# A change to a kernel

A Trainium2 kernel in raw Bass. Each change is traced through the code before it is run; then its result is given, and at the end why.

## The inputs

From the reference program:

~~~python
kernel_name = 'mk_lm_tower_d1_tok_ids1024_r4_c0cdb6'
~~~

The reference program's inputs, by name, type and shape:

~~~text
x: int32 [4, 1024]
L0_tok_coeff_weight: float32 [50257, 4]
L0_tok_base_embed_weight: float32 [4, 256]
L0_tok_lang_bias: float32 [4, 256]
L0_attn_Wv: float32 [256, 256]
L0_attn_bv: float32 [256]
L0_attn_Wo: float32 [256, 256]
L0_attn_bo: float32 [256]
L0_ffn_moe_router: float32 [256, 8]
L0_ffn_moe_w13: float32 [8, 256, 1024]
L0_ffn_moe_w2: float32 [8, 512, 256]
~~~

## The kernel

This version passes the check below. Parts that the changes do not touch are left out, as marked.

~~~python
import math
from contextlib import ExitStack
import concourse.bass as bass
from concourse import mybir
F32 = mybir.dt.float32
BF16 = mybir.dt.bfloat16
F16 = mybir.dt.float16
I32 = mybir.dt.int32
U32 = mybir.dt.uint32
ALU = mybir.AluOpType
ACT = mybir.ActivationFunctionType
X = mybir.AxisListType.X
ds = bass.ds
P = 128
NBATCH, S, D = 4, 1024, 256
T = NBATCH * S
NT = T // P
KT = S // P
H = 16
DK = D // H
NB = 4
NA = NB + 1
E, FF = 8, 512
PART = 32
NSPLIT = 6
HG = H // 4
XR0 = 64
XC0 = XR0 + NA
XROWS = XC0 + NB
QROWS = XROWS + NA * NA
# ... lines 31 to 33 left out
ETILES = 2 * T // P + E
# ... lines 35 to 38 left out
DE = D + E
SLOTS = T // P
# ... lines 41 to 43 left out
WIDE, BUFS, RING = 3, 2, 4
EARLY = 3
GROUPS = NBATCH * HG
GITEMS = 4 * 2 * KT
GQUADS = GITEMS // 4
ITEMS = GROUPS * GITEMS
# ... lines 50 to 56 left out
class Carve:
    def __init__(self, room):
        self.room, self.at = room, 0
    def __call__(self, name, shape, dt=F32):
# ... lines 61 to 63 left out
        view = self.room[0:shape[0], self.at:self.at + words]
        self.at += -(-words // 8) * 8
        assert self.at <= self.room.shape[1], (name, self.at, self.room.shape)
# ... lines 67 to 76 left out
        self.eng, self.sem, self.n = eng, sem, 0
# ... lines 78 to 81 left out
def attention(g, ins, out, sem, tmp, early, late, initial):
    PS, w13, w2 = g.PS, ins["w13"], ins["w2"]
    wo_s = g.shared[:, EARLY * 4 * D + RING * WIDE * 512:].rearrange("p (c d) -> p c d", c=2)
    base_s, lb_s, cst_s = early("base_s", [NB, D]), early("lb_s", [NB, D]), early("cst_s", [NB, D])
    bt, bc, msum = g.bt_ext[:, 0:D], early("bc", [NB, D]), early("msum", [NB, 2])
    wvT_s, bc_bc = early("wvT_s", [P, 2, D]), early("bc_bc", [P, 2, NB, NB])
    m5T, bv_s = early("m5T", [P, 2, NA]), early("bv_s", [P, 2])
    rep, kmov, m5_rows = early("rep", [P, 2, PART]), early("kmov", [P, 2, H, PART]), early("m5_rows", [P, 2, PART])
# ... lines 90 to 96 stand in the diff
    tmax, csum, tvar, tseed = late("tmax", [P, KT]), late("csum", [P, KT]), late("tvar", [P, KT]), late("tseed", [P, KT], I32)
    trstd, tt = late("trstd", [P, KT]), late("tt", [P, KT])
    kq = late("kq", [QROWS, H])
    z_c, xa = xtok[:, :, XC0:XROWS], xtok[:, :, XR0:XC0]
# ... lines 101 to 107 stand in the diff
    ak_mm, ak_copied, xq_copied = sem("ak_mm"), sem("ak_copied"), sem("xq_copied")
    own_mm, own_read, krb_ready = sem("own_mm"), sem("own_read"), sem("krb_ready")
    consts_ready, heads_in = sem("consts_ready"), sem("heads_in")
# ... lines 111 to 114 left out
    assert tmp.at >= XBUF * XW
    qf = tmp("qf", [P, 2, S], BF16)
    bo_wide, m_blk = tmp("bo_wide", [P, 2, H]), tmp("m_blk", [P, 2, 2, 2, NJ, NB])
# ... lines 118 to 121 left out
    z, z_blk = tmp("z", [P, 2, 4, NJ // 2, NB]), tmp("z_blk", [P, 2, 2, P])
    h1s, xn, rows = tmp("h1s", [P, 2, 2, DE]), tmp("xn", [P, 2, D]), tmp("rows", [P, 2, 2, XW], I32)
# ... lines 124 to 145 left out
    tmp.at = max(tmp.at, EXPERTS_ROOM)
# ... lines 147 to 149 left out
    u_mm, u_read, u_step, qf_ready = sem("u_mm"), sem("u_read"), sem("u_step"), sem("qf_ready")
# ... lines 151 to 156 left out
    rank_mm, rank_read, pos_ready = sem("rank_mm"), sem("rank_read"), sem("pos_ready")
# ... lines 158 to 163 left out
    blk_ready, pair_mm, pair_copied = sem("blk_ready"), sem("pair_mm"), sem("pair_copied")
# ... lines 165 to 172 left out
    pieces = []
    for e in range(E):
        for c in range(2):
# ... lines 176 to 181 stand in the diff
        piece = w_raw[:, n % WB, :]
        return piece if n < W13 else piece.rearrange("p (c d) -> p c d", c=4)
    def pieces_of(grp):
        return range(BESIDE * grp // GROUPS, BESIDE * (grp + 1) // GROUPS)
# ... lines 186 to 192 stand in the diff
    def tile_of(grp, kk):
        return KT * (grp // HG) + 2 * (grp % HG) + kk
    def sync(sp):
        out_rows = out[0:T].rearrange("(t p) d -> p t d", p=P)
# ... lines 197 to 209 left out
        def weights_and_keys():
# ... lines 211 to 213 left out
            for n in range(NB):
# ... lines 215 to 220 left out
            sp.dma_start(g.woT_s[:, :, 0:D], ins["woT"].rearrange("(c p) e -> p c e", p=P)).then_inc(later_in, 16)
            sp.dma_start(wo_s, ins["wo"].rearrange("(c p) d -> p c d", p=P)).then_inc(wo_in, 16)
            sp.wait_ge(kr_ready, 2)
# ... lines 224 to 231 stand in the diff
            sp.wait_ge(heads_ready, 1)
            for b in range(1, NBATCH):
                sp.dma_start(g.xT[0:XR0, S * b:S * b + S], g.xT[0:XR0, 0:S]).then_inc(heads_in, 16)
        if initial:
            weights_and_keys()
        for grp in range(GROUPS):
            for n in pieces_of(grp):
                load(n)
            if grp == 0:
                if initial:
# ... lines 242 to 250 left out
            load(n)
        store_x(GROUPS - 2)
        store_h(GROUPS - 1)
# ... lines 254 to 260 stand in the diff
    def tensor(pe):
        def query_product(grp, half):
            n, b, hg = 2 * grp + half, grp // HG, grp % HG
            if n >= 1:
                pe.wait_ge(u_read, n)
            if initial and half == 0 and grp == 1:
                pe.wait_ge(pair_copied, KT // 2)
            if initial and half == 0 and hg == 0:
# ... lines 269 to 272 left out
            pe.matmul(PS[:, UB, :], g.krb[:, b % 2, P * hg:P * hg + P],
                      g.xq[:, S * b + 512 * half:S * b + 512 * half + 512], start=True, stop=True).then_inc(u_mm, 1)
        def scores(u):
            if u >= BUFS:
# ... lines 277 to 283 stand in the diff
                r, k0 = slice(32 * slot, 32 * slot + 32), S * (grp // HG) + P * kt
                last = pe.matmul(PS[:, WIDE * (u % BUFS) + i, :], g.ak[r, k0:k0 + P],
                                 qf[r, grp % 2, 512 * c:512 * c + 512], start=True, stop=True)
            last.then_inc(scores_ready, 1)
        def sums(quad):
# ... lines 289 to 291 left out
            if initial and quad % (HG * GQUADS) == 0:
                pe.wait_ge(va_ready, grp // HG + 1)
            pe.wait_ge(exp_done, (4 * quad + 3) // WIDE + 1)
            for slot in range(4):
                last = pe.matmul(PS[32 * slot:32 * slot + 32, ACC, :], g.va[:, KT * (grp // HG) + kt, c, :],
                                 prob[:, (4 * quad + slot) % (RING * WIDE), :],
                                 start=kt == 0 and c == 0, stop=kt == KT - 1 and c == 1)
            last.then_inc(summed, 1)
        def fold(grp):
            pe.wait_ge(acc_copied, grp + 1)
            pe.wait_ge(u_read, min(2 * grp + 4, 2 * GROUPS))
            if grp >= 1:
# ... lines 304 to 309 stand in the diff
                pe.wait_ge(xT_copied, 2 * batch + 2)
            batch = preparing(grp, 2)
            if batch is not None:
# ... lines 313 to 323 left out
        def tile_rows(grp, kk):
            t = tile_of(grp, kk)
            if initial and grp == 0:
# ... lines 327 to 329 left out
            if initial and grp == HG:
# ... lines 331 to 335 left out
            pe.matmul(PS[:, UB, 0:DE], g.xT[0:XROWS, P * t:P * t + P], g.resid[:], start=True, stop=False)
            pe.matmul(PS[:, UB, 0:DE], z_blk[:, grp % 2, kk, :], g.pair[:, t % KT, :], start=False, stop=True).then_inc(h_mm, 1)
        def last_residuals():
            for kk in range(2):
                t = tile_of(LAST, kk)
                pe.matmul(PS[:, kk, 0:DE], g.xT[0:XROWS, P * t:P * t + P], g.resid[:], start=True, stop=False)
        def last_rows():
            pe.wait_ge(z_placed, LAST + 1)
            for kk in range(2):
                t = tile_of(LAST, kk)
                pe.matmul(PS[:, kk, 0:DE], z_blk[:, LAST % 2, kk, :], g.pair[:, t % KT, :], start=False, stop=True).then_inc(h_mm, 1)
# ... lines 347 to 352 left out
        def rank(grp):
            pe.wait_ge(chosen_ready, grp + 1)
            pe.wait_ge(u_read, min(2 * grp + 6, 2 * GROUPS))
            batch = preparing(grp + 1, 1)
            if batch is not None:
                pe.wait_ge(xT_copied, 2 * batch + 1)
            batch = preparing(grp + 1, 2)
            if batch is not None:
                pe.wait_ge(xq_copied, batch + 1)
            if initial and grp + 1 == GROUPS - HG:
                pe.wait_ge(flag_set, 1)
            pick = chosen[:].rearrange("p t e -> p (t e)")
            pe.matmul(PS[:, UB, TRI:TRI + 2 * E], g.tri_b[:], pick, start=True, stop=True)
            pe.matmul(PS[:, UB, TOT:TOT + 2 * E], g.ones_b[:], pick, start=True, stop=True).then_inc(rank_mm, 1)
        def pair_product(k):
# ... lines 368 to 375 stand in the diff
            last.then_inc(pair_mm, 1)
        def router_mean():
            pe.wait_ge(later_in, 64)
            pe.wait_ge(u_read, 2)
# ... lines 380 to 382 left out
        def router_products():
# ... lines 384 to 389 left out
            for k in range(2):
                last = pe.matmul(PS[0:NB, UB, 48:48 + E], g.bcT[:, k, :], rc[:, k, :], start=k == 0, stop=k == 1)
            last.then_inc(router_mm, 1)
        def bias_rows():
            pe.wait_ge(router_copied, 4)
            for c in range(2):
                pe.matmul(PS[0:H, UB, 64:64 + DE], g.m_rep[:, :, NB], g.woT_s[:, c, :], start=c == 0, stop=False)
            pe.matmul(PS[0:H, UB, 64:64 + D], g.ones[0:1, 0:H], g.bo_s[:], start=False, stop=False)
            for c in range(2):
                last = pe.matmul(PS[0:H, UB, 64 + D:64 + DE], bo_wide[:, c, :], rc[:, c, :], start=False, stop=c == 1)
# ... lines 400 to 405 left out
        def turn_keys(batch, bank):
            pe.wait_ge(ak_ready, batch + 1)
            for t in range(KT):
# ... lines 409 to 411 left out
        def own_scores(batch, bank):
            pe.wait_ge(xT_copied, 2 * batch + 2)
            for c in range(2):
                last = pe.matmul(PS[PART * c:PART * c + H, bank, :], kq[XR0:QROWS, :],
                                 g.xT[XR0:QROWS, S * batch + 512 * c:S * batch + 512 * c + 512], start=True, stop=True)
            last.then_inc(own_mm, 1)
        def weights_and_keys():
            pe.wait_ge(dve_out, BC)
            for c in range(2):
                last = pe.transpose(PS[:, 0, NB * c:NB * c + NB], bc[:, P * c:P * c + P], g.ident[0:NB, 0:NB])
            last.then_inc(pe_step, 1)
            pe.wait_ge(dve_out, BCT)
            pe.wait_ge(wv_in, 16)
            for c in range(2):
                for k in range(2):
                    last = pe.matmul(PS[:, 1, NB * c:NB * c + NB], wvT_s[:, k, P * c:P * c + P], g.bcT[:, k, :],
                                     start=k == 0, stop=k == 1)
            last.then_inc(pe_step, 1)
            pe.wait_ge(dve_out, PROD)
            for k in range(2):
                last = pe.matmul(PS[:, 3, 0:NB * NB], g.ones[:], bc_bc[:, k].rearrange("p m n -> p (m n)"),
                                 start=k == 0, stop=k == 1)
            last.then_inc(pe_step, 1)
            pe.wait_ge(dve_out, KMOV)
            for k in range(2):
                last = pe.matmul(PS[XR0:XC0, 4, :], m5T[:, k, :], kmov[:, k].rearrange("p h r -> p (h r)"),
                                 start=k == 0, stop=k == 1)
            last.then_inc(pe_step, 1)
            for k in range(2):
                last = pe.matmul(PS[0:PART, 6, :], m5_rows[:, k, :], kmov[:, k].rearrange("p h r -> p (h r)"),
                                 start=k == 0, stop=k == 1)
            last.then_inc(pe_step, 1)
            pe.wait_ge(dve_out, MMASK)
            for k in range(2):
                last = pe.matmul(PS[:, 5, 0:H * NA], mod_sel[:], mmask[:, k].rearrange("p h n -> p (h n)"),
                                 start=k == 0, stop=k == 1)
            last.then_inc(pe_step, 1)
# ... lines 449 to 451 left out
        def after(quad):
            grp, at = quad // GQUADS, quad % GQUADS
            if initial and grp == 0:
                if at == 0:
                    router_mean()
                if at == 1:
                    router_products()
                if at == 3:
                    bias_rows()
# ... lines 461 to 468 stand in the diff
                if at == f:
                    fold(grp - 1)
                if at == f + 1:
                    turn(grp - 1)
                if at in (f + 3, second):
                    tile_rows(grp - 1, int(at == second))
            if at in (f + 7, f + 9) and 1 <= grp < GROUPS - 1:
                query_product(grp + 1, int(at == f + 9))
            if at in (8, 10) and grp == 0:
                query_product(1, int(at == 10))
            ready = max(12, f + 10)
            if at == ready and preparing(grp, 1):
                pe.wait_ge(u_read, 2 * grp + 4)
                turn_tokens(preparing(grp, 1), 0, UB)
            if at == ready and preparing(grp, 2):
                pe.wait_ge(u_read, 2 * grp + 4)
                turn_keys(preparing(grp, 2), UB)
            if at == ready and initial and grp == GROUPS - HG:
                pe.wait_ge(u_read, 2 * grp + 4)
                worst_own()
            if at == (10 if grp == LAST else 14) and grp >= 1:
                rank(grp - 1)
            if at == 15 and preparing(grp, 1):
                pe.wait_ge(rank_read, grp)
                turn_tokens(preparing(grp, 1), 1, UB)
            if at == 15 and preparing(grp, 2):
                pe.wait_ge(rank_read, grp)
                own_scores(preparing(grp, 2), UB)
        def first_gap(grp):
            return next(at for at in (1, 2, 3) if gap_follows(GQUADS * grp + at))
        def gap_follows(quad):
            return quad % 3 == 2
        if initial:
# ... lines 502 to 505 left out
            pe.wait_ge(kq_in, 16 * NA)
            pe.wait_ge(kr_copied, 1)
# ... lines 508 to 542 left out
    def gpsimd(pool):
# ... lines 544 to 554 left out
        def gather(batch):
            for t in range(KT * batch, KT * batch + KT):
                pool.indirect_dma_start(g.cw[:, t, :], None, ins["coeff"],
                                        bass.IndirectOffsetOnAxis(g.xi[:, t:t + 1].bitcast(U32), 0)).then_inc(gathered[batch], 16)
        def values(batch):
            pool.wait_ge(xtok_ready, batch + 1)
            for c in range(2):
                last = pool.tensor_copy(g.va[:, KT * batch:KT * batch + KT, c, 8 * c:8 * c + NA], xa)
            last.then_inc(va_ready, 1)
        def constants():
            step = Chain(pool, pool_step)
            own_head = g.xT[0:H, 0:S]
            step(pool.memset(g.xT[0:XR0, 0:S], 0.0))
# ... lines 568 to 580 left out
            step(pool.iota(g.iota_i[:, 0:ECOLS], [[0, ECOLS // 2], [2 * P, 2]], 2 * T, 2))
            step(pool.tensor_copy(g.spare_row[:], g.iota_i[:, 0:ECOLS]))
            step(pool.iota(g.pair_no[:], [[2 * P, NT], [1, 2]], 0, 2))
            step(pool.memset(g.blank[:], 4 * T))
            pool.sem_inc(consts_ready, 1)
        if initial:
# ... lines 587 to 595 left out
            gather(3)
            constants()
        pool.memset(z_blk[:], 0.0).then_inc(blk_zeroed, 1)
# ... lines 599 to 605 stand in the diff
            if initial and grp == GROUPS - HG:
                pool.wait_ge(krb_ready, NBATCH)
            for n in pieces_of(grp):
# ... lines 609 to 629 left out
    def scalar(act):
        token_units = {(GITEMS * HG * (batch - 1) + 4 * 12) // WIDE: batch for batch in range(1, NBATCH)} if initial else {}
        gap_units = {(GITEMS * (grp + 2) + 4 * 9) // WIDE: grp for grp in range(GROUPS - 2)}
# ... lines 633 to 635 left out
        def high(n):
            act.wait_ge(w_in[n % WB], 16 * (n // WB + 1))
            act.copy(pieces[n][1], raw(n)).then_inc(w_hi, 1)
        def exponents(batch):
            act.wait_ge(submax, batch + 1)
            act.activation(g.cw[:, KT * batch:KT * batch + KT], g.cw[:, KT * batch:KT * batch + KT], ACT.Exp).then_inc(exped, 1)
        def first_tokens():
# ... lines 643 to 648 stand in the diff
            act.wait_ge(ak_mm, 1)
            act.wait_ge(xq_set, 1)
            act.copy(g.xq[0:32, 0:S].rearrange("p (j r) -> p j r", j=NJ),
                     PS[0:32, 2, :].bitcast(BF16).rearrange("p (r j) -> p j r", j=NJ)).then_inc(xq_copied, 1)
            act.copy(g.ak[:, 0:S], PS[:, 2, :].bitcast(BF16)).then_inc(ak_copied, 1)
        if initial:
            first_tokens()
        for u in range(UNITS):
# ... lines 657 to 659 left out
            n, buf, at = len(unit_items(u)), WIDE * (u % BUFS), WIDE * (u % RING)
            act.activation(prob[:, at:at + n, :].rearrange("p n q -> p (n q)"),
# ... lines 662 to 676 left out
        act.copy(rows_h[:, LAST % 2, :, 0:D], xn[:]).then_inc(halved, 1)
# ... lines 678 to 681 left out
    def vector(dve):
        link = Chain(dve, dve_step)
        def query_features(grp, half):
# ... lines 685 to 688 left out
            dve.scalar_tensor_tensor(ures[:], u1[:], g.part_c[:, 0:1], PS[:, UB, :], ALU.mult, ALU.add).then_inc(u_read, 1)
            dve.wait_ge(u_read, n + 1)
            dve.tensor_copy(u2[:], ures[:]).then_inc(u_step, 1)
            dve.wait_ge(u_step, 2 * n + 2)
            if half == 0 and grp >= 2:
                dve.wait_ge(scores_ready, (GITEMS * (grp - 1) - 1) // WIDE + 1)
            dve.scalar_tensor_tensor(qf[:, grp % 2, 512 * half:512 * half + 512], u2[:], g.part_c[:, 1:2], ures[:],
                                     ALU.mult, ALU.add).then_inc(qf_ready, 1)
            dve.wait_ge(qf_ready, n + 1)
        def fold_out(grp):
            dve.wait_ge(folded, grp + 1)
            sums = PS[:, UB, 0:256].rearrange("p (i s r) -> p i s r", i=4, s=8)
            dve.reciprocal(rden[:], sums[:, :, :, NB]).then_inc(rden_step, 1)
            dve.wait_ge(rden_step, grp + 1)
            for c in range(2):
                sums = PS[:, UB, 0:256].rearrange("p (i c s r) -> p c s i r", i=4, c=2, s=4)
                last = dve.tensor_tensor(z[:, grp % 2, :, 4 * c:4 * c + 4, :], sums[:, c, :, :, 0:NB],
                                         rden[:].rearrange("p i (c s) -> p c s i", c=2)[:, c].unsqueeze(3).to_broadcast([P, 4, 4, NB]),
# ... lines 707 to 716 left out
        def copy_rows(grp, kk):
# ... lines 718 to 720 left out
            dve.tensor_copy(h1s[:, grp % 2, kk, :], PS[:, kk if grp == LAST else UB, 0:DE]).then_inc(h_copied, 1)
        def choose(grp):
# ... lines 723 to 733 left out
            dve.tensor_tensor(chosen[:], picked[:, 0:2, :], picked[:, 2:4, :], ALU.add).then_inc(chosen_ready, 1)
# ... lines 735 to 783 left out
        def weigh(grp):
# ... lines 785 to 788 left out
            dve.scalar_tensor_tensor(w[:, :, 1], gap[:, grp % 2, 1, :], -1.0, w[:, :, 0], ALU.add, ALU.mult).then_inc(rows_ready, 1)
        def rank_read_out(grp):
# ... lines 791 to 794 left out
            dve.tensor_tensor(place[:].rearrange("p t e -> p (t e)"), PS[:, UB, TRI:TRI + 2 * E],
                              now.rearrange("p t e -> p (t e)"), ALU.add).then_inc(rank_read, 1)
# ... lines 797 to 810 left out
        def tiles_out():
# ... lines 812 to 828 left out
            dve.tensor_tensor(row[:], over[:], g.row_no[:], ALU.add).then_inc(row_ready, 1)
# ... lines 830 to 853 left out
        def tokens_shifted(batch):
            cw = g.cw[:, KT * batch:KT * batch + KT]
            dve.wait_ge(gathered[batch], 16 * KT)
            link(dve.tensor_reduce(tmax[:], cw, X, ALU.max))
            dve.tensor_tensor(cw, cw, tmax[:].unsqueeze(2).to_broadcast([P, KT, NB]), ALU.subtract).then_inc(submax, 1)
# ... lines 859 to 870 left out
        def tokens_normal(batch):
# ... lines 872 to 882 left out
            dve.tensor_tensor(xtok[:, :, XROWS:QROWS].rearrange("p t (n m) -> p t n m", n=NA),
                              xa.unsqueeze(3).to_broadcast([P, KT, NA, NA]),
                              xa.unsqueeze(2).to_broadcast([P, KT, NA, NA]), ALU.mult).then_inc(xtok_ready, 1)
        def tokens_split(batch):
# ... lines 887 to 895 left out
            dve.tensor_copy(ak_rep[:], ak_one[:].unsqueeze(2).to_broadcast([P, KT, 4, PART])).then_inc(ak_ready, 1)
        def tokens_out(batch, half):
            dve.wait_ge(xT_mm, 2 * batch + half + 1)
            dve.tensor_copy(g.xT[XR0:QROWS, S * batch + 512 * half:S * batch + 512 * half + 512],
                            PS[XR0:QROWS, UB, :]).then_inc(xT_copied, 1)
# ... lines 901 to 910 left out
        def shift_rows(batch):
# ... lines 912 to 914 left out
            dve.tensor_scalar(g.krb[PART:PART + H, batch % 2, :], g.pat[:], shift_p[:, batch:batch + 1], None, ALU.mult).then_inc(krb_ready, 1)
        def worst_ready():
            dve.tensor_reduce(all_own[:], own[:, 2, :].unsqueeze(1), X, ALU.max).then_inc(all_ready, 1)
        def flag_out():
# ... lines 919 to 921 left out
            dve.tensor_scalar(g.flag[:], worst[:, 1:2], -1.0, 1.0, ALU.mult, ALU.add).then_inc(flag_set, 1)
        def weights_and_keys():
            def give(instruction):
                instruction.then_inc(dve_out, 1)
            dve.memset(g.krb[:], 0.0)
            dve.memset(g.ones[:], 1.0)
            dve.memset(xtok[:, :, 0:XR0], 0.0)
# ... lines 929 to 936 left out
            link(dve.tensor_tensor(base_s[:], base_s[:], lb_s[:], ALU.add))
            link(dve.tensor_scalar(cst_s[:], cst_s[:], 0.1, None, ALU.mult))
            link(dve.scalar_tensor_tensor(bt, base_s[:], float(D) ** 0.5, cst_s[:], ALU.mult, ALU.add))
            link(dve.reduce_sum(msum[:, 0:1], bt, X))
            link(dve.tensor_scalar(msum[:, 1:2], msum[:, 0:1], -1.0 / D, None, ALU.mult))
            give(dve.tensor_scalar(bc[:], bt, msum[:, 1:2], None, ALU.add))
            dve.memset(kq[XR0:QROWS, :], 0.0).then_inc(kr_ready, 1)
            dve.memset(rep[:], 0.0)
            dve.memset(m5_rows[:], 0.0)
            dve.wait_ge(pe_step, 1)
            give(dve.tensor_copy(g.bcT[:], PS[:, 0, 0:2 * NB].rearrange("p (c n) -> p c n", c=2)))
            dve.wait_ge(dve_out, BCT)
            give(dve.tensor_tensor(bc_bc[:], g.bcT[:].unsqueeze(3).to_broadcast([P, 2, NB, NB]),
                                   g.bcT[:].unsqueeze(2).to_broadcast([P, 2, NB, NB]), ALU.mult))
            dve.memset(g.xq[:].bitcast(U32), ONE_PAIR).then_inc(xq_set, 1)
            dve.wait_ge(pe_step, 2)
            dve.tensor_copy(m5T[:, :, NB:NA], bv_s[:].unsqueeze(2))
            give(dve.tensor_copy(m5T[:, :, 0:NB], PS[:, 1, 0:2 * NB].rearrange("p (c n) -> p c n", c=2)))
            dve.wait_ge(dve_out, M5T)
            link(dve.tensor_scalar(rep[:, :, 0:NSPLIT * NA].rearrange("p c (s n) -> p c s n", n=NA),
                                   m5T[:].unsqueeze(2).to_broadcast([P, 2, NSPLIT, NA]), 1.0 / DK ** 0.5, None, ALU.mult))
            dve.tensor_copy(m5_rows[:, :, 0:NSPLIT * NA].rearrange("p c (s n) -> p c s n", n=NA),
                            m5T[:].unsqueeze(2).to_broadcast([P, 2, NSPLIT, NA]))
            for c in range(2):
                last = dve.tensor_tensor(kmov[:, c], rep[:, c].unsqueeze(1).to_broadcast([P, H, PART]),
                                         head_mask[:, c].unsqueeze(2).to_broadcast([P, H, PART]), ALU.mult)
            give(last)
            for c in range(2):
                dve.tensor_tensor(mmask[:, c], m5T[:, c].unsqueeze(1).to_broadcast([P, H, NA]),
                                  head_mask[:, c].unsqueeze(2).to_broadcast([P, H, NA]), ALU.mult)
            link(dve.tensor_scalar(mod_i[:], mod_i[:], DK - 1, None, ALU.bitwise_and))
            give(dve.tensor_scalar(mod_sel[:], mod_i[:], 0.0, None, ALU.is_equal))
            dve.wait_ge(pe_step, 3)
            link(dve.tensor_scalar(g.vb[:], PS[:, 3, 0:NB * NB], 1.0 / D, None, ALU.mult))
            dve.memset(ak_one[:, :, NSPLIT * NA:PART], 0.0)
            dve.wait_ge(const_ready, 3)
            dve.tensor_copy(g.row_no[:], g.iota_p[:])
            link(dve.tensor_scalar(g.iota_p[:], g.iota_p[:], PART - 1, None, ALU.bitwise_and))
            link(dve.tensor_copy(g.part_r[:], g.iota_p[:]))
            for col, lowest in ((0, 3 * NA), (1, 5 * NA)):
                dve.tensor_scalar(g.part_c[:, col:col + 1], g.part_r[:], float(lowest), -1.0, ALU.is_ge, ALU.mult)
            dve.memset(g.pat[:], 0.0).then_inc(dve_step, 1)
            link.n += 1
            dve.wait_ge(dve_step, link.n)
            ones_at = g.pat[:].rearrange("p (h r) -> p h r", h=H)[:, :, 0:NSPLIT * NA]
            ones_at = ones_at.rearrange("p h (s n) -> p h s n", n=NA)[:, :, :, NB]
            dve.tensor_copy(ones_at, g.ident[0:H, 0:H].unsqueeze(2).to_broadcast([H, H, NSPLIT]))
# ... lines 984 to 1001 stand in the diff
            dve.wait_ge(pe_step, 6)
            dve.tensor_copy(g.m_rep[:].rearrange("p h n -> p (h n)"), PS[:, 5, 0:H * NA])
        def pair_blocks(k):
            for c in range(2):
                last = dve.tensor_tensor(m_blk[:, k % 2, c], g.m_rep[:, 2 * k:2 * k + 2, 0:NB].unsqueeze(2).to_broadcast([P, 2, NJ, NB]),
                                         g.j_mask[:, c].unsqueeze(1).unsqueeze(3).to_broadcast([P, 2, NJ, NB]), ALU.mult)
            last.then_inc(blk_ready, 1)
        def pair_out(k):
            dve.wait_ge(pair_mm, k + 1)
            dve.tensor_copy(g.pair[:, k, :], PS[:, UB, 0:DE]).then_inc(pair_copied, 1)
        def router_out():
            dve.wait_ge(later_in, 64)
            dve.wait_ge(router_mm, 1)
            dve.scalar_tensor_tensor(rc[:], PS[:, UB, 0:E].unsqueeze(1).to_broadcast([P, 2, E]), -1.0 / D, g.rt_s[:],
                                     ALU.mult, ALU.add).then_inc(router_copied, 1)
            dve.wait_ge(router_mm, 2)
            dve.tensor_copy(g.bt_ext[:, D:DE], PS[0:NB, UB, 48:48 + E]).then_inc(router_copied, 1)
            dve.tensor_copy(g.woT_s[:, :, D:DE], PS[:, UB, 16:16 + 2 * E].rearrange("p (c e) -> p c e", c=2)).then_inc(router_copied, 1)
            dve.tensor_copy(bo_wide[:], g.bo_col[:].unsqueeze(2).to_broadcast([P, 2, H])).then_inc(router_copied, 1)
            dve.wait_ge(router_mm, 3)
            dve.tensor_copy(g.resid[0:H, :], PS[0:H, UB, 64:64 + DE]).then_inc(router_copied, 1)
        def pairs_first():
            pair_blocks(0)
            pair_blocks(1)
            router_out()
# ... lines 1027 to 1037 stand in the diff
        query_features(0, 1)
        if initial:
            dve.scalar_tensor_tensor(g.krb[0:PART, 1, :], k2[:], g.part_c[0:PART, 1:2], kres[:], ALU.mult, ALU.add)
            dve.memset(g.resid[:], 0.0)
            pairs_first()
        for grp in range(GROUPS):
            if preparing(grp - 1, 1):
# ... lines 1045 to 1050 stand in the diff
                link(dve.tensor_copy(run[:, 0, 0, :], g.expert_base[:]))
            if grp >= 2:
                normalise(grp - 2)
# ... lines 1054 to 1075 left out
            if initial and grp == GROUPS - HG:
# ... lines 1077 to 1079 left out
            if grp + 1 < GROUPS:
                query_features(grp + 1, 0)
            if grp >= 1:
# ... lines 1083 to 1090 stand in the diff
                rank_read_out(grp - 1)
                places_out(grp - 1)
                normalise(grp - 1)
# ... lines 1094 to 1100 left out
            if initial and grp == GROUPS - HG:
# ... lines 1102 to 1105 left out
            dve.tensor_scalar(acc_s[:], PS[:, ACC, :], TINY, None, ALU.add).then_inc(acc_copied, 1)
# ... lines 1107 to 1125 left out
    return sync, gpsimd, lows_left, vector, scalar, tensor
def row_maxima(g, sem, tmp):
    PS = g.PS
# ... lines 1129 to 1136 stand in the diff
    def sync(sp):
# ... lines 1138 to 1146 stand in the diff
        dve.memset(xTr[:], 0.0).then_inc(zeroed, 1)
        dve.memset(u_s[:], 0.0).then_inc(zeroed, 1)
        dve.wait_ge(zeroed, 2)
        with dve.Fori(0, NBATCH) as b:
            with dve.Fori(0, KT) as q:
                t = b * KT + q
                dve.wait_ge(u_mm, t + FREE)
                dve.tensor_copy(xtile[XR0:XC0, 0, :], g.xT[XR0:XC0, ds(t * P, P)]).then_inc(tile_in, 1)
# ... lines 1155 to 1166 left out
        link = Chain(dve, taken)
        for n in range(2):
            for k in range(3):
                dve.tensor_copy(g.krb[32 * k + 32:32 * k + 32 + H, n, :], g.pat[:])
        for n in range(8):
            dve.wait_ge(turned, n + 1)
            shift = PS[0:H, n, :]
            spread = g.xq[:, S * (n // 2):S * (n // 2) + S].rearrange("p (j r) -> p r j", j=NJ)[:, 32 * (n % 2):32 * (n % 2) + 32, :]
# ... lines 1175 to 1179 left out
            dve.tensor_copy(spread[64:64 + H], part[:, 1].rearrange("p (r j) -> p r j", j=NJ))
            link(dve.tensor_copy(spread[96:96 + H], rest[:, 1].rearrange("p (r j) -> p r j", j=NJ)))
    def tensor(pe):
# ... lines 1183 to 1196 stand in the diff
                for h in range(H):
                    m = 2 + 2 * (h % 2)
                    pe.wait_ge(maxed, t * H + max(h - 1, 0) + FREE)
# ... lines 1200 to 1209 left out
def experts(g, out, sem, tmp, lows_left):
    PS = g.PS
# ... lines 1212 to 1223 left out
    assert tmp.at <= EXPERTS_ROOM
# ... lines 1225 to 1259 left out
    def gpsimd(pool):
        def gather(j):
            pool.indirect_dma_start(xs_w[:, j % XBUF, :], None, g.xrows,
                                    bass.IndirectOffsetOnAxis(g.idx_tok[:, j:j + 1].bitcast(U32), 0),
                                    bounds_check=T - 1, oob_is_err=False).then_inc(xs_in[j % XBUF], 16)
# ... lines 1265 to 1269 left out
        def scatter(m, apart):
# ... lines 1271 to 1276 left out
            pool.indirect_dma_start(out, bass.IndirectOffsetOnAxis(g.idx_tok[:, m:m + 1].bitcast(U32), 0),
                                    y_s[:, m % XBUF, :], None, bounds_check=T + 2 * P - 1, oob_is_err=True,
                                    compute_op=ALU.add).then_inc(y_out[m % 2], 16)
# ... lines 1280 to 1347 left out
    def scalar(act):
# ... lines 1349 to 1352 left out
        def copy_y(k, j):
            act.wait_ge(y_mm, j + 1)
            act.wait_ge(y_free, j + 2)
            act.copy(y_s[:, k, :], PS[:, YB[k % 2], 0:D]).then_inc(y_copied, 1)
# ... lines 1357 to 1359 left out
        def body(i, last):
            for k in range(XBUF):
# ... lines 1362 to 1365 left out
                elif k == 0:
                    act.wait_ge(hid_turned, 1)
                    act.copy(hidT[:, XBUF - 1, 0:4, :], PS[:, HTB, :].rearrange("p (c r) -> p c r", c=4)).then_inc(hi_ready, 1)
        steps(act, body)
    def vector(dve):
        def hidden(k, j, round_):
            pair = xs_w[:, k, D:XW].bitcast(F32)
            dve.wait_ge(xT_in[k], 16 * round_ + 16)
            dve.tensor_scalar(weight[:, k % 2:k % 2 + 1], g.second[:, ds(j, 1) if not isinstance(j, int) else slice(j, j + 1)],
                              pair[:, 1:2], pair[:, 0:1], ALU.mult, ALU.add).then_inc(weighed, 1)
# ... lines 1376 to 1396 left out
def tower(nc, ins, out):
    with ExitStack() as whole:
        def held(name, shape, dt=F32):
            return whole.enter_context(nc.sbuf_tensor(name, shape, dt))
        made = {}
        def sem(name):
            if name not in made:
                made[name] = whole.enter_context(nc.semaphore(name))
            return made[name]
# ... lines 1406 to 1412 stand in the diff
        g.identb = held("identb", [P, P], BF16)
        g.fold_sel = held("fold_sel", [P, 64])
        g.tri_b, g.ones_b = held("tri_b", [P, P], BF16), held("ones_b", [P, P], BF16)
        g.ones = held("ones", [P, P])
        g.iota_i, g.iota_r = held("iota_i", [P, P], I32), held("iota_r", [P, P])
        g.spare_row, g.blank = held("spare_row", [P, ECOLS]), held("blank", [P, P], I32)
        g.pair_no, g.expert_base = held("pair_no", [P, NT, 2], I32), held("expert_base", [P, E])
        g.iota_p = held("iota_p", [P, 1], I32)
        g.part_r, g.part_c, g.row_no = held("part_r", [P, 1]), held("part_c", [P, 2]), held("row_no", [P, 1])
        g.flag, g.more, g.warm = held("flag", [1, 1], I32), held("more", [1, 1], I32), held("warm", [1, 1])
        g.idx_tok, g.second = held("idx_tok", [P, ECOLS], I32), held("second", [P, ECOLS])
        g.tile_expert = held("tile_expert", [1, ECOLS + 1], I32)
        g.iota_e = g.iota_r[:, 0:E]
        g.shared = held("shared", [P, EARLY * 4 * D + RING * WIDE * 512 + 2 * D])
# ... lines 1427 to 1436 stand in the diff
        w13_room = held("w13_p", [P, E, 4 * FF])
        g.w13_p = w13_room[:].rearrange("p e f -> p (e f)").bitcast(BF16).rearrange("p (e w c f) -> p w c e f", e=E, w=2, c=2)
        g.w2_p = g.shared[:, 0:E * 4 * D].bitcast(BF16).rearrange("p (e w c d) -> p w c e d", w=2, c=4, e=E)
        room = held("room", [P, ROOM])
        met = sem("met")
        early = w13_room[:, 0:E - 1].rearrange("p e f -> p (e f)")
# ... lines 1443 to 1451 left out
        sp_a, pool_a, lows_a, dve_a, act_a, pe_a = attention(g, ins, out, sem, Carve(room[:]), Carve(early), Carve(late), True)
# ... lines 1453 to 1455 left out
        sp_b, pool_b, lows_b, dve_b, act_b, pe_b = attention(g, ins, out, sem_again, Carve(room[:]), Carve(early), Carve(late), False)
# ... lines 1457 to 1487 left out
def kernel(**inputs):
# ... lines 1489 to 1494 left out
    arrays = {
        "x_t": np.ascontiguousarray(given["x"].reshape(NT, P).T),
# ... lines 1497 to 1499 left out
        "wvT": np.ascontiguousarray(given["L0_attn_Wv"].T),
        "bv_col": np.ascontiguousarray(bv.reshape(2, P).T),
        "woT": np.ascontiguousarray(given["L0_attn_Wo"].T),
# ... lines 1503 to 1516 left out
~~~

## The check

Each version is built for the chip and then run in the instruction-level simulator with its race detector on. The run must end, and the outputs must be finite and agree with the reference within bounds. A version can fail by a data race, a semaphore race, a deadlock, NaN or inf, wrong values, a read of memory that it has not written, or a refusal by the build. The simulator fills memory that was never written with NaN and refuses most reads of bytes that still belong to an earlier tile.

## Change 1, to the kernel above

~~~diff
--- before.py
+++ after.py
@@ -90,7 +90,7 @@
     k1, k2, kres = early("k1", [PART, H * PART], BF16), early("k2", [PART, H * PART], BF16), early("kres", [PART, H * PART])
     head_i, head_mask, mmask = early("head_i", [P, 2, H], I32), early("head_mask", [P, 2, H]), early("mmask", [P, 2, H, NA])
     mod_i, mod_sel, tri_f = early("mod_i", [P, P], I32), early("mod_sel", [P, P]), early("tri_f", [P, P])
-    kn, kr = early("kn", [XC0, NA, H]), early("kr", [XC0, H * PART])
+    kn = early("kn", [XC0, NA, H])
     xtok = late("xtok", [P, KT, QROWS])
     ak_one, ak_rep = late("ak_one", [P, KT, PART], BF16), late("ak_rep", [P, KT, 4, PART], BF16)
     quad, a_res = late("quad", [P, KT, NB, NB]), late("a_res", [P, 2, KT, NA])
@@ -101,7 +101,8 @@
     pool_step = sem("a_pool_step")
     x_in, small_in, wv_in, later_in = sem("x_in"), sem("small_in"), sem("wv_in"), sem("later_in")
     const_ready, gathered = sem("const_ready"), [sem(f"gathered{b}") for b in range(NBATCH)]
-    kr_ready, kq_in, kr_copied, kr_saved = sem("kr_ready"), sem("kq_in"), sem("kr_copied"), sem("kr_saved")
+    kr_ready, kq_in, kr_copied, k_halved = sem("kr_ready"), sem("kq_in"), sem("kr_copied"), sem("k_halved")
+    kres_ready = sem("kres_ready")
     dve_out, pe_step, va_zeroed, xq_set = sem("w_dve_out"), sem("w_pe_step"), sem("va_zeroed"), sem("xq_set")
     submax, exped, xtok_ready, va_ready = sem("submax"), sem("exped"), sem("xtok_ready"), sem("va_ready")
     ak_ready, xT_mm, xT_copied = sem("ak_ready"), sem("xT_mm"), sem("xT_copied")
@@ -176,6 +177,7 @@
             pieces.append((w13[e, P * c:P * c + P, :], g.w13_p[:, 0, c, e, :], g.w13_p[:, 1, c, e, :]))
     for e in range(E):
         pieces.append((w2[e].rearrange("(c p) d -> p c d", p=P), g.w2_p[:, 0, :, e, :], g.w2_p[:, 1, :, e, :]))
+    PAIRS = {(1, 0): 4, (2, 1): 5, (3, 12): 6, (3, 13): 7}
     W13 = 2 * E
     BESIDE = W13 + EARLY
     def raw(n):
@@ -186,7 +188,7 @@
     def unit_items(u):
         return range(WIDE * u, min(WIDE * u + WIDE, ITEMS))
     def place_of(item):
-        return item // GITEMS, item % GITEMS // 8, item % 8 // 4, item % 4
+        return item // GITEMS, item % (GITEMS // 2) // 4, item % GITEMS // (GITEMS // 2), item % 4
     def preparing(grp, step):
         batch = grp // HG + 1
         return batch if initial and grp % HG == step and batch < NBATCH else None
@@ -224,8 +226,6 @@
             for n in range(NA):
                 sp.dma_start(kq[XROWS + NA * n:XROWS + NA * n + NA, :],
                              kn[XR0:XC0, n, :]).then_inc(kq_in, 16)
-            sp.wait_ge(kr_copied, 1)
-            sp.dma_start(g.kr_rows, kr[XR0:XC0, :]).then_inc(kr_saved, 16)
             sp.wait_ge(router_copied, 3)
             sp.dma_start(g.resid[XC0:XROWS, :], g.bt_ext[:]).then_inc(ex_in, 16)
         def heads_of_batches():
@@ -254,7 +254,6 @@
         store_x(GROUPS - 1)
         if initial:
             sp.wait_ge(heads_in, 16 * (NBATCH - 1))
-            sp.wait_ge(kr_saved, 16)
         for k in range(2):
             sp.wait_ge(h_stored[k], 16 * (GROUPS // 2))
             sp.wait_ge(x_stored[k], 16 * (GROUPS // 2))
@@ -277,7 +276,7 @@
                 pe.wait_ge(exp_done, u - BUFS + 1)
             for i, item in enumerate(unit_items(u)):
                 grp, kt, c, slot = place_of(item)
-                if item % GITEMS in (0, 4):
+                if item % (GITEMS // 2) == 0:
                     pe.wait_ge(qf_ready, 2 * grp + 1 + c)
                 if initial and item % (HG * GITEMS) == 0:
                     pe.wait_ge(ak_copied, grp // HG + 1)
@@ -304,6 +303,9 @@
                 pe.wait_ge(rank_read, grp)
             if initial and grp == 0:
                 pe.wait_ge(consts_ready, 1)
+            if initial and grp in (0, 1):
+                pe.wait_ge(pair_copied, 5 + grp)
+            if initial and grp == 3:
                 pe.wait_ge(pair_copied, KT)
             batch = preparing(grp, 1)
             if batch is not None:
@@ -368,8 +370,12 @@
             pe.wait_ge(blk_ready, k + 1)
             if k >= 1:
                 pe.wait_ge(pair_copied, k)
-            if k == KT // 2:
+            if k == 4:
                 pe.wait_ge(u_read, 4)
+            if k == 5:
+                pe.wait_ge(xT_copied, 4)
+            if k == 6:
+                pe.wait_ge(u_read, 10)
             for c in range(2):
                 last = pe.matmul(PS[:, UB, 0:DE], m_blk[:, k % 2, c].rearrange("p h j n -> p (h j n)"),
                                  g.woT_s[:, c, :], start=c == 0, stop=c == 1)
@@ -461,8 +467,8 @@
                     pe.wait_ge(router_copied, 5)
                 if at in (4, 5, 6, 7):
                     pair_product(at - 4)
-                if at in (11, 12, 13, 14):
-                    pair_product(at - 7)
+            if initial and (grp, at) in PAIRS:
+                pair_product(PAIRS[grp, at])
             f = first_gap(grp)
             second = f + 4 if grp == LAST else f + 6
             if grp >= 1:
@@ -599,7 +605,6 @@
         pool.wait_ge(blank_in, 16 * (TROWS // P))
         if initial:
             pool.wait_ge(qf_ready, 1)
-            pool.wait_ge(kr_saved, 16)
         for grp in range(GROUPS):
             if preparing(grp, 2) is not None:
                 values(preparing(grp, 2))
@@ -643,6 +648,13 @@
             act.wait_ge(dve_out, BC)
             act.activation(g.warm[0:1, 0:1], g.ident[0:1, 0:1], ACT.Exp)
             exponents(0)
+            act.wait_ge(pe_step, 4)
+            act.copy(kn[XR0:XC0], PS[XR0:XC0, 4, :].rearrange("p (h r) -> p r h", h=H)[:, 0:NA]).then_inc(kr_ready, 1)
+            act.copy(g.kr, PS[XR0:XC0, 4, :]).then_inc(kr_copied, 1)
+            act.wait_ge(pe_step, 5)
+            act.copy(k1[:], PS[0:PART, 6, :]).then_inc(k_halved, 1)
+            act.wait_ge(kres_ready, 1)
+            act.copy(k2[:], kres[:]).then_inc(k_halved, 1)
             for half in range(2):
                 act.wait_ge(xT_mm, half + 1)
                 act.copy(g.xT[XR0:QROWS, 512 * half:512 * half + 512], PS[XR0:QROWS, half, :]).then_inc(xT_copied, 1)
@@ -984,18 +996,14 @@
             for c in range(2):
                 dve.tensor_copy(g.j_mask[:, c].rearrange("p (q j) -> p q j", q=2),
                                 head_mask[:, c].rearrange("p (j q) -> p q j", q=2))
-            dve.wait_ge(pe_step, 4)
-            dve.tensor_copy(kn[XR0:XC0], PS[XR0:XC0, 4, :].rearrange("p (h r) -> p r h", h=H)[:, 0:NA]).then_inc(kr_ready, 1)
             tokens_shifted(0)
-            dve.tensor_copy(kr[XR0:XC0, :], PS[XR0:XC0, 4, :]).then_inc(kr_copied, 1)
             tokens_varied(0)
             tokens_normal(0)
+            dve.wait_ge(k_halved, 1)
+            dve.scalar_tensor_tensor(kres[:], k1[:], g.part_c[0:PART, 0:1], PS[0:PART, 6, :], ALU.mult, ALU.add).then_inc(kres_ready, 1)
             tokens_split(0)
-            dve.wait_ge(pe_step, 5)
-            k_rows = PS[0:PART, 6, :]
-            link(dve.tensor_copy(k1[:], k_rows))
-            link(dve.scalar_tensor_tensor(kres[:], k1[:], g.part_c[0:PART, 0:1], k_rows, ALU.mult, ALU.add))
-            link(dve.tensor_copy(k2[:], kres[:]))
+            dve.wait_ge(kres_ready, 1)
+            dve.wait_ge(k_halved, 2)
             dve.scalar_tensor_tensor(g.krb[0:PART, 0, :], k2[:], g.part_c[0:PART, 1:2], kres[:], ALU.mult, ALU.add)
             own_top(0, 4)
             shift_rows(0)
@@ -1027,11 +1035,10 @@
             for k in range(KT // 2):
                 pair_out(k)
                 pair_blocks(k + 2)
-        def pairs_last():
-            for k in range(KT // 2, KT):
-                pair_out(k)
-                if k + 2 < KT:
-                    pair_blocks(k + 2)
+        def pair_after(k):
+            pair_out(k)
+            if k + 2 < KT:
+                pair_blocks(k + 2)
         if initial:
             weights_and_keys()
         query_features(0, 0)
@@ -1045,6 +1052,8 @@
                 tokens_out(preparing(grp - 1, 1), 1)
             if preparing(grp - 1, 2):
                 own_top(preparing(grp - 1, 2), UB)
+            if initial and grp in (1, 2):
+                pair_after(3 + grp)
             if grp == (1 if initial else 0):
                 if initial:
                     dve.wait_ge(consts_ready, 1)
@@ -1083,8 +1092,9 @@
                 choose(grp - 1)
             if grp + 1 < GROUPS:
                 query_features(grp + 1, 1)
-            if initial and grp == 0:
-                pairs_last()
+            if initial and grp == 3:
+                pair_after(6)
+                pair_after(7)
             if grp >= 2:
                 weigh(grp - 2)
             if grp == LAST:
@@ -1129,8 +1139,6 @@
     xTr, xtile = tmp("xTr", [P, T]), tmp("xtile", [XROWS, 2, P])
     part, rest = tmp("rm_part", [H, 2, 512], BF16), tmp("rm_rest", [H, 2, 512])
     u_s, rmax = tmp("u_s", [P, HG, 4, P]), tmp("rmax", [P, NT, H])
-    kr = tmp("rm_kr", [XC0, H * PART])
-    kr_back = sem("rm_kr_back")
     zeroed, replicated, u_mm, u_copied = sem("rm_zeroed"), sem("rm_replicated"), sem("rm_u_mm"), sem("rm_u_copied")
     tile_in, scored, maxed, negated = sem("rm_tile_in"), sem("rm_scored"), sem("rm_maxed"), sem("rm_negated")
     turned, taken = sem("rm_turned"), sem("rm_taken")
@@ -1138,9 +1146,7 @@
         sp.wait_ge(zeroed, 2)
         for k in range(4):
             sp.dma_start(xTr[32 * k:32 * k + NA, :], g.xT[XR0:XC0, 0:T]).then_inc(replicated, 16)
-        sp.dma_start(kr[XR0:XC0, :], g.kr_rows).then_inc(kr_back, 16)
         sp.wait_ge(replicated, 64)
-        sp.wait_ge(kr_back, 16)
     def vector(dve):
         dve.sem_inc(u_copied, FREE)
         dve.sem_inc(maxed, FREE)
@@ -1183,14 +1189,13 @@
         pe.sem_inc(u_mm, FREE)
         pe.sem_inc(scored, FREE)
         pe.wait_ge(replicated, 64)
-        pe.wait_ge(kr_back, 16)
         with pe.Fori(0, NBATCH) as b:
             with pe.Fori(0, KT) as q:
                 t = b * KT + q
                 pe.wait_ge(tile_in, t + 1)
                 pe.wait_ge(u_copied, t + FREE)
                 for k in range(HG):
-                    last = pe.matmul(PS[:, 0, P * k:P * k + P], kr[XR0:XC0, P * k:P * k + P], xtile[XR0:XC0, 0, :],
+                    last = pe.matmul(PS[:, 0, P * k:P * k + P], g.kr[:, P * k:P * k + P], xtile[XR0:XC0, 0, :],
                                      start=True, stop=True)
                 last.then_inc(u_mm, 1)
                 pe.wait_ge(u_copied, t + 1 + FREE)
@@ -1406,7 +1411,6 @@
         g = Parts()
         g.PS = whole.enter_context(nc.psum_tensor("PS", [P, 8, 512], F32))
         g.xrows = nc.dram_tensor("xrows", (T, XW), I32, kind="Internal").ap()
-        g.kr_rows = nc.dram_tensor("kr_rows", (NA, H * PART), F32, kind="Internal").ap()
         g.slots = nc.dram_tensor("slots", (TROWS * P, 1), I32, kind="Internal").ap()
         g.table = g.slots.rearrange("(a b) o -> a (b o)", b=P)
         g.ident = held("ident", [P, P])
@@ -1427,10 +1431,12 @@
         g.ring = g.shared[:, EARLY * 4 * D:EARLY * 4 * D + RING * WIDE * 512]
         g.pair, g.resid = held("pair", [P, KT, DE]), held("resid", [XROWS, DE])
         g.xT = held("xT", [QROWS, T])
-        g.woT_s, g.bt_ext, g.bcT = held("woT_s", [P, 2, DE]), held("bt_ext", [NB, DE]), held("bcT", [P, 2, NB])
+        few = held("few", [P, H * PART // 2 + DE])
+        g.kr = few[XR0:XC0, 0:H * PART]
+        g.woT_s, g.bt_ext, g.bcT = held("woT_s", [P, 2, DE]), few[0:NB, H * PART // 2:], held("bcT", [P, 2, NB])
         g.rt_s, g.bo_col, g.bo_s = held("rt_s", [P, 2, E]), held("bo_col_s", [P, 2]), held("bo_s", [1, D])
         g.m_rep, g.j_mask = held("m_rep", [P, H, NA]), held("j_mask", [P, 2, NJ])
-        g.krb, g.pat, g.xq = held("krb", [P, 2, H * PART], BF16), held("pat", [H, H * PART], BF16), held("xq", [P, T], BF16)
+        g.krb, g.pat, g.xq = held("krb", [P, 2, H * PART], BF16), few[0:H, 0:H * PART // 2].bitcast(BF16), held("xq", [P, T], BF16)
         g.ak = held("ak", [P, T], BF16)
         g.va = held("va", [P, NT, 2, PART])
         g.xi, g.cw, g.vb = held("xi", [P, NT], I32), held("cw", [P, NT, NB]), held("vb", [P, NB * NB])
~~~

### Trace

1. Hunks, in the diff's order.
   - The early carve `kr` goes. `kr_saved` gives way to `k_halved`, and `kres_ready` is new.
   - `PAIRS = {(1, 0): 4, (2, 1): 5, (3, 12): 6, (3, 13): 7}` is new.
   - `place_of` now runs all kt for c=0, then all kt for c=1. The `qf_ready` wait moves to items 0 and 32.
   - The DRAM copy of kr and its waits on SP and Pool go.
   - `fold` waits on `pair_copied` 5, 6 and KT for grp 0, 1 and 3.
   - `pair_product` gains waits at k=4, 5, 6.
   - Pair products 4 to 7 move out of grp 0 on PE, and `pair_after` moves them on DVE.
   - The kn, kr, k1 and k2 copies go to ACT (banks 4 and 6).
   - `row_maxima` reads `g.kr` and loses `rm_kr`. `few` holds kr, bt_ext and pat.

2. Does `few` overlap itself? XR0=64, XC0=69, H*PART=512 and DE=264, so `few` has 520 columns.
   - `g.kr` is partitions 64..68, columns 0..511.
   - `g.bt_ext` is partitions 0..3, columns 256..519, shape [4, 264].
   - `g.pat` is partitions 0..15, words 0..255, which is 512 bf16.

   The three regions are disjoint. The size is 2080 bytes against 1056 + 1024 = 2080 before, so there is no growth.

3. Who writes `g.kr` before `row_maxima` reads it? `act.copy(g.kr, PS[XR0:XC0, 4, :]).then_inc(kr_copied, 1)` does, and PE has `pe.wait_ge(kr_copied, 1)` in the first pass. The matmul pairs `g.kr[:, ...]` at partition 64 with `xtile[XR0:XC0]` at partition 64. Nothing printed writes those bytes again. This closes.

4. Can `kr_ready` 2 be met by the wrong increments? There are two printed increments, the DVE memset of kq and the ACT kn copy. The total is 2 and SP waits for 2, so both are needed. `kn` is written before the `kq_in` DMAs.

5. Bank 6 chain. ACT waits `pe_step` 5, copies k1, and `k_halved` becomes 1. DVE waits for 1, reads k1 and bank 6 into kres, and increments `kres_ready`. ACT waits for that, writes k2, and `k_halved` becomes 2. DVE waits for both before krb. The two engines' reads of bank 6 are ordered by `k_halved` 1. Could this cycle? `exponents(0)` precedes these copies on ACT, and DVE needs only `exped` for `tokens_normal(0)`. PE gives `pe_step` 5 without needing any of the new semaphores. DVE computes kres before `tokens_split(0)`, and the ACT copies of xT come later. There is no cycle.

6. Item order, with GITEMS=64.
   - Item 0 gives kt 0, c 0. Item 28 gives kt 7, c 0.
   - Item 32 gives kt 0, c 1. Item 63 gives kt 7, c 1, slot 3.

   `sums` has `start=kt == 0 and c == 0`, true on the first quad only, and stop is true on the last. The waits at 0 and 32 ask for 2*grp+1 and 2*grp+2. A qf half is rewritten only after `scores_ready` covers the whole of group grp-2. This closes.

7. Pair 4 at (1,0). PE waits for `blk_ready` 5 (6 exist after `pairs_first`), `pair_copied` 4 and `u_read` 4, so UB has been read. DVE runs `pair_after(4)` at the start of grp 1. The next UB writer is `fold(0)` at f=1 (quad 17 % 3 = 2), which waits for `pair_copied` 5. Ordered.

8. Pair 5 at (2,1). The previous UB user is `turn_tokens(1, 1, UB)`, read by `tokens_out`, which takes `xT_copied` to 4, and k=5 waits for 4. The next UB writer is `fold(1)` at f=3 (quad 35), which waits for `pair_copied` 6. `tile_rows(2, ..)` reads pairs 4 and 5 after that. Ordered.

9. Pairs 6 and 7 in grp 3. Here f=2 (quad 50 % 3 = 2), and the query products for grp 4 are at 9 and 11.
   - at 12: `pair_product(6)` waits for `u_read` 10, the read of query n=9. Ordered.
   - at 13: `pair_product(7)` waits for `blk_ready` 8 (block 7 is issued after `pair_out(5)`) and `pair_copied` 7. Ordered.
   - at 14: `if at == (10 if grp == LAST else 14) and grp >= 1: rank(grp - 1)` gives `rank(2)`, the next UB writer, with start=True into `PS[:, UB, TRI:TRI + 2 * E]` and TOT.

   What orders `rank(2)` after `pair_out(7)` has read `PS[:, UB, 0:DE]`?

10. The body of `rank` is printed whole.
    - `chosen_ready` 3 comes from `choose(2)`, which DVE issues before `query_features(4, 1)`, hence before `pair_after(6)`.
    - `u_read` min(10, 32)=10 is the wait already met by pair 6.
    - `preparing(3, 1)` and `preparing(3, 2)` are both None, and 3 is not GROUPS-HG=12.

    No wait on `pair_copied` 8 is there. The only printed one is in `fold(3)`, in grp 4.

11. Does another chain supply it? Between at 13 and at 14 PE issues the sums of quad 62 and perhaps scores.
    - Sums wait for `exp_done`. ACT's printed waits lead to scores, tokens and halves, none to `pair_copied`.
    - Scores reaching item 256 of grp 4 need `qf_ready` 9, and DVE gives that in `query_features(4, 0)`, again before `pair_after(6)`.

    On DVE, `pair_out(7)` waits for `pair_mm` 8 and then reads. `rank_read_out(2)` comes after it, but that orders DVE's own read of rank, not PE's write. PE's own order does nothing for a DVE read.

12. So the DVE read of bank UB and the PE write of bank UB by `rank(2)` are unordered. The value of TRI is in a left-out line. If the columns overlap, pair 7 can be overwritten. If they do not, the bank and quadrants are still the same, and the Trainium skill's PSUM page says TensorE writing while VectorE reads one bank × quadrant is a collision even at disjoint columns. In the old schedule pairs 4 to 7 lay in grp 0, where `grp >= 1` keeps `rank` out and `fold(0)` waited for all eight.

13. Remaining places. `tile_rows(3, ..)` follows `fold(3)`, which waits for `pair_copied` 8, so pairs 6 and 7 are read late enough. m_blk has two slots, and `pair_blocks(k + 2)` follows `pair_out(k)`, which waits for the matmul that read the slot. The left-out main loop of PE could hold waits, but the printed lines give no reason for a `pair_copied` 8 at that point.

14. Forecast: the storage move, the ACT copies and the item order hold. The missing order is between `pair_out(7)` on DVE and `rank(2)` on PE, on bank UB, in the first pass on every run. A race detector meets it before any value reaches an output, and wrong values could only be its consequence.

Verdict before the run: it fails with a data race (chance of passing: 8 in 100).

### Result

The version failed with a data race.

~~~text
PsumBankConflict: PSUM bank conflict (core 0): DVE READ(PS) and the earlier PE WRITE(PS) both use PSUM bank 7, partitions 0-31, and nothing orders them: the earlier instruction is PE instruction #638 and engine DVE is only synchronized with PE instructions through #626.
Prior Instruction I-13071 :  PE Matmult out=[dt.float32@PS_set+3888:[[4096, 128], [1, 16]]] in=[dt.bfloat16@room_set+13264:[[22000, 128], [1, 16]], dt.bfloat16@ones_b_set:[[128, 128], [1, 128]]] start_tensor_calc=True stop_tensor_calc=True tile_size=(128, 128) tile_position=(0, 0)  update:S[rank_mm]++1
Current Instruction I-5217 : DVE TensorCopy wait:S[pair_mm]>=8 out=[dt.float32@pair_set+1848:[[2112, 128], [1, 264]]] in=[dt.float32@PS_set+3584:[[4096, 128], [1, 264]]]  update:S[pair_copied]++1
~~~

## Trying a fix

Steps 9 to 12 found this fault. The DVE TensorCopy that waits for pair_mm 8 is pair_out(7); the PE Matmult that updates rank_mm is the TOT product of rank(2), 304 columns into bank 7. A repair can make PE wait for pair_copied 8 before it.

~~~diff
--- before.py
+++ after.py
@@ -364,4 +364,6 @@
             if initial and grp + 1 == GROUPS - HG:
                 pe.wait_ge(flag_set, 1)
+            if initial and grp == 2:
+                pe.wait_ge(pair_copied, KT)
             pick = chosen[:].rearrange("p t e -> p (t e)")
             pe.matmul(PS[:, UB, TRI:TRI + 2 * E], g.tri_b[:], pick, start=True, stop=True)
~~~

The wait puts both matmuls of rank(2) after the read by pair_out(7), whose increment is the eighth. It cannot cycle: DVE issues pair_after(6) and pair_after(7) before rank_read_out(2), and they need only pair_mm 7 and 8, given at 12 and 13. Pairs 4, 5 and 6 already have guards on both sides. The remaining risk is a later fault, likely in left-out lines, such as room shared with m_blk. Chance of passing: 85 in 100.

The patched version passed the check.

The patched version passed the check but was not run on a chip. The run confirms that a wait before `rank(2)` removes the reported conflict and the check found no second fault or deadlock behind it. It cures the fault: PE gives up running `rank(2)` beside the copy of pair 7, and the schedule of the change stays. The later `pair_copied` wait in `fold(3)` is left redundant. The risk named for `m_blk` was a guess at left-out lines, and did not show.

## Why change 1 failed

The Trainium skill's PSUM page supplies the rule: TensorE writing and VectorE reading one bank × quadrant at once collide, even at disjoint columns. The old kernel ran all pair products in group 0. There `grp >= 1` kept `rank` out, and `fold(0)` waited for all eight copies.

A run on a chip could go wrong if the accesses overlap in time: by that page, error status 1004 and wrong data read. Not run.

The trace in hindsight. The forecast was right, by the right cause. Steps 9 to 12 decided it, and they hold. Step 1 is wrong in one detail: the wait at k=4 is not gained, since `KT // 2` is 4 and the old code had the same `u_read` wait there; only k=5 and k=6 gain waits. The result settles the doubt of step 12 for the reported write: its columns do not overlap the 264 that the copy reads, so the bank conflict is the fault there. TRI is still not printed. Step 5's claim that DVE needs `exped` for `tokens_normal(0)`, step 11's account of ACT and step 13's remark on the PE main loop rested partly on left-out lines. The patched version's pass supports them without proving each.

To carry over. When a PSUM read-out is moved to a later slot of a shared bank, find the next matmul that writes that bank in a quadrant that the read touches, whatever its columns, and check that something orders it after the read, such as a wait of PE at or before that matmul; a wait in a later user comes too late.
